# A change to a kernel

A Trainium2 kernel in raw Bass. Each change is traced through the code before it is run; then its result is given, and at the end why.

## The inputs

From the reference program:

~~~python
kernel_name = 'mk_decoder_postln_d1_seqx_r4_9bbc1a'
~~~

The reference program's inputs, by name, type and shape:

~~~text
x: float32 [8, 256, 512]
ctx_512: float32 [8, 256, 128]
L0_attn_Wq: float32 [512, 512]
L0_attn_Wk: float32 [512, 128]
L0_attn_Wv: float32 [512, 128]
L0_attn_Wo: float32 [512, 512]
L0_xattn_Wq: float32 [512, 512]
L0_xattn_Wkv_expand: float32 [1024, 128]
L0_xattn_Wout: float32 [512, 512]
L0_ffn_amp_w: float32 [512, 512]
L0_ffn_amp_b: float32 [512]
L0_ffn_ph_w: float32 [512, 512]
L0_ffn_ph_b: float32 [512]
L0_ffn_ent_w: float32 [2, 512, 2048]
L0_ffn_ent_b: float32 [2, 2048]
L0_ffn_ent_pw: float32 [2, 2048, 512]
L0_ffn_ent_pb: float32 [2, 512]
L0_ffn_path_w: float32 [2, 2, 512, 512]
L0_ffn_path_b: float32 [2, 2, 512]
L0_ffn_phase: float32 [2, 2, 512]
L0_ffn_ln3_g: float32 [2, 512]
L0_ffn_ln3_b: float32 [2, 512]
L0_ffn_ln4_g: float32 [2, 512]
L0_ffn_ln4_b: float32 [2, 512]
~~~

## The kernel

This version passes the check below. Parts that the changes do not touch are left out, as marked.

~~~python
from contextlib import ExitStack
import concourse.bass as bass
from concourse import mybir
F32 = mybir.dt.float32
F32R = mybir.dt.float32r
BF16 = mybir.dt.bfloat16
ALU = mybir.AluOpType
ACT = mybir.ActivationFunctionType
AX = mybir.AxisListType
P = 128
B, S, D = 8, 256, 512
L = 128
NH, HD = 16, 32
NKV = 4
KT = D // P
TT = S // P
HG = P // HD
NG = NH // HG
EW = 4 * D
ET = EW // P
NL, NP = 2, 2
BT = 4
NB = B * S // (BT * P)
# ... lines 24 to 28 left out
N_COLS = 2 * KT + 2 * (2 * NL - 1) * KT + NL * KT
# ... lines 30 to 42 left out
    def __init__(self, full, drained, s_hi=None):
        self.full, self.drained = full + [s_hi], drained + [None]
# ... lines 45 to 47 left out
        self.at = {}
        self.ring = 0
    def after(self, it=0):
# ... lines 51 to 59 left out
        self.at[name] = (bank, self.count[bank])
    def take_hi(self, name):
        self.take(("hi", name), len(self.full) - 1)
    def bank(self, name):
        return self.at[name][0]
    def value(self, it, name):
        bank, k = self.at[name]
        return it * self.per[bank] + (self.base[bank] + k)
    def begin(self, eng):
        for sem in self.full + self.drained:
# ... lines 70 to 73 left out
        self.eng, self.plan, self.it = eng, plan, it
# ... lines 75 to 80 left out
    def wait_drained(self, name):
        self.eng.wait_ge(self.plan.drained[self.plan.bank(name)], self.plan.value(self.it, name))
    def filled(self, name, ins):
        ins.then_inc(self.plan.full[self.plan.bank(name)], 1)
    def drain(self, name, ins):
        ins.then_inc(self.plan.drained[self.plan.bank(name)], 1)
def wait_alone(eng, sem, value, s_passed):
    eng.wait_ge(sem, value)
    eng.sem_inc(s_passed, 1)
def split_products(t, out, lhs, rhs, kts, first=True, last=True):
# ... lines 91 to 95 left out
def build(nc, A):
    with ExitStack() as whole:
        def sem(name):
            return whole.enter_context(nc.semaphore(name))
        def sb(ctx, name, shape, dt=F32):
            return ctx.enter_context(nc.sbuf_tensor(name, shape, dt))
        banks = [whole.enter_context(nc.psum_tensor(f"bank{i}", [P, 512], F32)) for i in range(8)]
# ... lines 103 to 107 left out
        s_const, s_passed = sem("s_const"), sem("s_passed")
# ... lines 109 to 135 left out
    def __init__(self, before, own, after, base, r=None, stride=0, last=False):
        self.last = last
        self.before, self.own, self.after = before, own, after
# ... lines 139 to 144 left out
    def groups(self, first, per=1, off=0):
# ... lines 146 to 159 left out
        own, after = self.own, self.after
# ... lines 161 to 221 left out
        i, bank = self.slot[name], R_BANKS[self.at[name][0]]
# ... lines 223 to 238 left out
        self.full, self.drained, self.s_hi = full, drained, s_hi
# ... lines 240 to 256 left out
    def count(self, at, hi_at, name, bank=None):
# ... lines 258 to 262 left out
        at[name] = n, self.made[n]
# ... lines 264 to 267 left out
        bank, n = t.at[name]
        return n if t.r is None else t.r * t.per[bank] + n
    def tile(self, t, name, banks):
        return banks[R_BANKS[t.at[name][0]]]
    def wait_free(self, eng, t, name):
        bank, n = t.at[name]
# ... lines 274 to 288 left out
    def wait_drained(self, eng, t, name):
        eng.wait_ge(self.drained[t.at[name][0]], self.value(t, name))
    def filled(self, t, name, ins):
        ins.then_inc(self.full[t.at[name][0]], 1)
    def drain(self, t, name, ins):
        ins.then_inc(self.drained[t.at[name][0]], 1)
LOADS = 3 * 16
def attention_phase(nc, ctx, sb, sem, A, banks, zone, zone_raw, acc, ident, s_const, s_passed, ffn):
# ... lines 297 to 306 left out
    RR = 3
# ... lines 308 to 325 left out
    pair = raw[:, RR - 1, :, :]
# ... lines 327 to 334 left out
    bias_sums = [bias_sum[:, :], sv[:, :, :, :].rearrange("p b t k -> p (b t k)")]
# ... lines 336 to 338 left out
    xres = sb(ctx, "xres", [P, TT, D])
    stats = sb(ctx, "stats", [P, TT, 6])
    mv = sb(ctx, "mv", [P, TT, 2])
    rstd = sb(ctx, "rstd", [P, TT, 2])
    half = ffn.nhalf[:, 0:1]
    mask = sb(ctx, "mask", [P, S])
    s_fraw = [sem(f"s_fraw{i}") for i in range(RR)]
    s_eb, s_fhi, s_flo, s_fb = sem("s_eb"), sem("s_fhi"), sem("s_flo"), sem("s_fb")
# ... lines 347 to 353 left out
    s_xo = sem("s_xo")
# ... lines 355 to 366 left out
    pr = Products([sem(f"s1_full{i}") for i in range(len(R_BANKS))], [sem(f"s1_drained{i}") for i in range(len(R_BANKS))], sem("s1_hi"))
    pro = Turn(None, None, "self", -1)
    pro.at, pro.hi_at, pro.slot = {}, {}, {}
    for name in PROLOGUE:
        pr.count(pro.at, pro.hi_at, name)
    first = Turn(None, "self", "self", 0)
# ... lines 373 to 377 left out
    flush = Turn("cross", None, None, 2 * B)
    ROUNDS = (B - 2) // 2
    unit_at, unit_turn = 0, {}
# ... lines 381 to 410 left out
    s_wraw = {"w_k": ffn.s_mean, "w_v": ffn.s_wcen, "w_o": ffn.s_col}
# ... lines 412 to 436 left out
    CROSS_PIECES = [("w_ckv", 0, OFF_CKV)] + [("w_cq", c, OFF_CQ + c * D) for c in range(KT)] + [("w_ckv", 1, OFF_CKV + D)] + \
                   [("w_cout", c, OFF_COUT + c * D) for c in range(KT)]
    KEYS, QUERIES, VALUES, OUTPUTS = 1, 1 + KT, 2 + KT, 2 + 2 * KT
# ... lines 440 to 450 left out
    if True:
        def sync(q):
            xT_of = A["xT"].rearrange("(k p) (b s) -> b p k s", p=P, b=B)
            ctx_of = A["ctxT"].rearrange("p (b s) -> b p s", b=B)
            x_of, x1_of, x2_of = (A[n].rearrange("b (t p) d -> b p t d", p=P) for n in ("x", "x1", "x2"))
# ... lines 456 to 470 left out
            def load_gate(g):
                if g < GR:
                    wait_alone(q, s_flo, NL * ET, s_passed)
                    wait_alone(q, s_fb, NL * ET, s_passed)
                else:
                    wait_alone(q, s_glo, g - GR + 1, s_passed)
                w, c = divmod(gate_piece(g), KT)
# ... lines 478 to 485 stand in the diff
                    q.dma_start(A["fd"][l, 0][:, KT, :], bias_sums[l]).then_inc(s_fd[KT], 16)
            def path_index(t):
# ... lines 488 to 648 left out
        def gpsimd(g):
# ... lines 650 to 679 left out
            def body(t):
# ... lines 681 to 725 left out
                for i in range(t.steps()):
# ... lines 727 to 742 left out
                    if t is first and i == 3:
                        for n in LAST_OUTPUTS:
                            piece_lo(n)
                    if i == (0 if t is last_self else 1) and t.after == "cross":
# ... lines 747 to 754 stand in the diff
                links += 1
# ... lines 756 to 776 left out
        def scalar(s):
# ... lines 778 to 787 left out
            def hi(t, name, out, scale=1.0):
                pr.wait_full(s, t, name)
                src = pr.tile(t, name, banks)[:, 0:512 if len(out.shape) == 3 else out.shape[1]]
                if len(out.shape) == 3:
                    src = src.rearrange("p (k s) -> p k s", k=KT)
                s.activation(out, src, ACT.Copy, scale=scale).then_inc(pr.s_hi, 1)
# ... lines 794 to 864 left out
            def body(t):
# ... lines 866 to 872 left out
                def step(i):
                    def exponentials(u):
# ... lines 875 to 879 left out
                        for c, j in enumerate(heads):
                            ins = s.activation(prob[:, u, c * width:(c + 1) * width], banks[u][:, c * width:(c + 1) * width], ACT.Exp,
                                               scale=-1.0, bias=nmax[:, i % 2, qt, j:j + 1], accum_out=den[:, i % 2, qt, j:j + 1])
# ... lines 883 to 898 left out
                for i in range(t.steps()):
# ... lines 900 to 905 left out
                        pr.wait_full(s, t, ("wo", TT - 1))
# ... lines 907 to 924 stand in the diff
            every_turn(s, body)
        def vector(v):
            def weights(first, last):
                for n in range(first, last):
# ... lines 929 to 943 left out
            def lo(t, name, hi, out, scale=1.0):
                pr.wait_hi(v, t, name)
                src = pr.tile(t, name, banks)[:, 0:512 if len(out.shape) == 3 else out.shape[1]]
                if len(out.shape) == 3:
                    src = src.rearrange("p (k s) -> p k s", k=KT)
                pr.drain(t, name, v.scalar_tensor_tensor(out, src, scale, hi.bitcast(F32), ALU.mult, ALU.subtract))
            def projection(t, name):
# ... lines 951 to 967 left out
                elif kind == "sv":
                    pr.wait_full(v, t, name)
                    pr.drain(t, name, v.tensor_copy(vT, pr.tile(t, name, banks)[:, 0:S]))
                    pr.wait_drained(v, t, name)
                    v.sem_inc(s_vT, 1)
                elif kind == "vt":
                    pr.wait_full(v, t, name)
                    pr.drain(t, name, v.tensor_copy(sv[:, t.par, :, :], pr.tile(t, name, banks)[:, 0:S].rearrange("p (t k) -> p t k", t=TT)))
# ... lines 976 to 991 left out
            def add_unit(t, name):
                n = name[1]
                l, chunk, m = n // (ET // 2 * KT), n // KT % (ET // 2), n % KT
                pr.wait_full(v, t, name)
                if chunk == 0:
# ... lines 997 to 1006 stand in the diff
                v.wait_ge(s_hi, 1)
                v.tensor_tensor(xT[:, 0, 1, half, :], xT_raw[:, half, :], xT[:, 0, 0, half, :].bitcast(F32), ALU.subtract).then_inc(s_lo, 1)
# ... lines 1009 to 1013 left out
            def body(t):
                def maxima(i, u):
                    wait_alone(v, s_S, t.groups(i - 1, U, u + 1), s_passed)
                    width, qt = (P, 0) if u == 0 else (S, 1)
                    for c, j in enumerate(range(HG) if u == 0 else range(2 * (u - 1), 2 * u)):
                        scored = banks[u][:, c * width:(c + 1) * width]
                        ins = v.tensor_tensor_reduce(scored, scored, mask[:, S - width:S], scale=-1.0, scalar=3e38, op0=ALU.add, op1=ALU.min,
                                                     accum_out=nmax[:, i % 2, qt, j:j + 1])
# ... lines 1022 to 1067 left out
                for i in range(t.steps()):
                    step(i)
# ... lines 1070 to 1078 stand in the diff
                    weights(*split_at(t, i, True))
                    for name in t.fillers(i):
# ... lines 1081 to 1084 left out
                        elif name[0] not in GATES:
                            projection(t, name)
                    if ready and i == t.steps() - 1:
                        normalise(*ready)
# ... lines 1089 to 1099 stand in the diff
            every_turn(v, body)
        def tensor(t_):
# ... lines 1102 to 1126 left out
            def fused(t, name):
                n = name[1]
                chunk, m = n // KT, n % KT
# ... lines 1130 to 1301 left out
        for bank in S_BANKS:
            pr.wait_all(t, bank)
    def stored(q):
        wait_alone(q, s_xo, flush.lin(16), s_passed)
# ... lines 1306 to 1310 left out
def gate_products(t, bank, gates, xT, gate, m):
    off = {"amp": OFF_AMP, "ph": OFF_PH}[gate]
    return split_products(t, bank[:, :].rearrange("p (a s) -> p a s", a=2), lambda h, c: gates[:, h, off + c * D + m * P:off + c * D + (m + 1) * P],
# ... lines 1314 to 1324 stand in the diff
    first, last = b == 0, b == NB - 1
    turned = [("xt", i) for i in range(BT)]
    order = [("z0", n) for n in range(KT)]
    order += [("c", 0), ("a", 0)] if first else [] if last else turned
    order += [("z1", n) for n in range(KT)]
# ... lines 1330 to 1336 stand in the diff
        self.A, self.s_passed = A, s_passed
        small = sb(whole, "cols", [P, N_COLS + KT + TURNED * KT + 1])
        self.cols, self.path_bias = small[:, 0:N_COLS], small[:, N_COLS:N_COLS + KT]
        self.row_mean, self.eps = small[:, N_COLS + KT:N_COLS + KT + TURNED * KT], small[:, N_COLS + KT + TURNED * KT:]
        self.half_ampb = sb(whole, "half_ampb", [P, KT])
        self.ones = sb(whole, "ones", [P, P])
        self.nhalf = sb(whole, "nhalf", [P, BT])
# ... lines 1344 to 1353 left out
        self.xb = [xb0, sb(over, "xb1", [P, BT, D])]
# ... lines 1355 to 1357 left out
        self.stage_raw = [raw0, raw1, raw2, raw0]
        bias = sb(over, "stage_bias", [P, 4, D])
        self.y = sb(over, "y", [P, BT, D])
        self.sum_hi = sb(over, "sum_hi", [P, BT * P], F32R)
        self.root = sb(over, "root", [P, BT * P])
        self.sum_lo = sb(over, "sum_lo", [P, BT * P], F32R)
        self.inverse = sb(over, "inverse", [P, BT * P])
# ... lines 1365 to 1367 left out
        self.rstd = sb(over, "rstd3", [P, BT, 2])
        self.centres = sb(over, "centres", [P, BT])
        self.c = sb(over, "c", [P, TURNED, KT])
        self.c_sum = sb(over, "c_sum", [P, 1])
        self.var2, self.rstd2 = sb(over, "var2", [P, BT]), sb(over, "rstd2", [P, BT])
# ... lines 1373 to 1379 stand in the diff
        self.s_wraw = [sem(f"s3_wraw{i}") for i in range(LAYERS)]
        self.s_mean, self.s_wcen, self.s_col = sem("s3_mean"), sem("s3_wcen"), sem("s3_col")
        self.s_id, self.s_whi, self.s_wlo = sem("s3_id"), sem("s3_whi"), sem("s3_wlo")
        self.s_sums, self.s_pbias = sem("s3_sums"), sem("s3_pbias")
        self.s_c = sem("s3_const")
        self.s_xb0 = sem("s3_x2")
        self.s_xb = [sem("s3_xb0"), sem("s3_xb1")]
        self.s_u, self.s_sin = sem("s3_u"), sem("s3_sin")
        self.s_h0 = sem("s3_h0")
        self.s_h0hi, self.s_h0lo = sem("s3_h0hi"), sem("s3_h0lo")
# ... lines 1390 to 1394 left out
    def gain(self, s, k):
        c = 2 * KT + 2 * KT * s + k
        return self.cols[:, c:c + 1]
    def shift(self, s, k):
        c = 2 * KT + 2 * KT * s + KT + k
        return self.cols[:, c:c + 1]
# ... lines 1401 to 1407 left out
    def load_second_input(self, q):
        x2_of = self.A["x2"].rearrange("(n b) (t p) d -> n p (b t) d", p=P, b=BT // TT)
# ... lines 1410 to 1428 left out
    def h0_hi(self, s, m, n):
        s.wait_ge(self.s_h0, n)
        s.activation(self.hT[:, 0, m, :], self.wave[:, m % 2, :], ACT.Copy, scale=SQRT_HALF).then_inc(self.s_h0hi, 1)
    def h0(self, v, m, n):
        v.wait_ge(self.s_sin, n)
# ... lines 1434 to 1506 stand in the diff
            ins.then_inc(self.s_wlo, 1)
    def column(self, s, what):
        return 16 + 3 * s + {"sum": 1, "total": 2, "centred": 3}[what]
    def column_sum(self, v, s, bank):
        own = self.path_bias if s == 1 else self.cols[:, N_COLS - (NL - s // 2) * KT:N_COLS - (NL - s // 2 - 1) * KT]
        if s == 1:
            v.wait_ge(self.s_pbias, 16 * NL)
        ins = v.tensor_tensor(self.c[:, s, :], bank[:, 0:KT], own, ALU.add)
        ins.then_inc(self.s_col, 1)
    def column_centred(self, v, s, bank):
        v.tensor_reduce(self.c_sum[:, :], bank[:, 0:KT], AX.X, ALU.add).then_inc(self.s_col, 1)
        v.wait_ge(self.s_col, self.column(s, "total"))
        v.scalar_tensor_tensor(self.c[:, s, :], self.c_sum[:, 0:1].broadcast_to([P, KT]), -1.0 / D, self.c[:, s, :], ALU.mult, ALU.add).then_inc(self.s_col, 1)
        v.wait_ge(self.s_col, self.column(s, "centred"))
    def last_column(self):
        return self.column(TURNED, "sum")
def ffn_phase(sem, A, banks, zone, ident, s_passed, ffn, scores_free, stored):
    gate_w = zone[:, :].rearrange("p (h c) -> p h c", h=2)
    W, xb, xT, hT, y = ffn.W, ffn.xb, ffn.xT, ffn.hT, ffn.y
# ... lines 1526 to 1532 stand in the diff
    s_cen, s_sum, s_shift, s_scaled = sem("s3_cen"), sem("s3_sum"), sem("s3_shift"), sem("s3_scaled")
    s_fin = sem("s3_fin")
    s_out = sem("s3_out")
    full = [sem(f"s3_full{i}") for i in range(8)]
    drained = [sem(f"s3_drained{i}") for i in range(8)]
# ... lines 1538 to 1556 left out
    if True:
        def sync(q):
            x2_of = A["x2"].rearrange("(n b) (t p) d -> n p (b t) d", p=P, b=BT // TT)
            wait_alone(q, ffn.s_col, ffn.column(2, "sum"), s_passed)
            ffn.load_second_input(q)
# ... lines 1562 to 1582 stand in the diff
                    m = b * LN + number[b][u]
                    wait_alone(g, s_agg, m, s_passed)
                    g.tensor_scalar(rstd[:, i, 0:1], mv[:, i, 1:2], EPS, None, ALU.add).then_inc(s_var, 1)
                    g.wait_ge(s_var, m)
                    g.tensor_tensor(rstd[:, i, 1:2], rstd[:, i, 0:1], nhalf[:, 0:1], ALU.pow).then_inc(s_rstd, 1)
                def add_residual(i):
                    wait_alone(g, s_scaled, i + 1, s_passed)
                    g.tensor_tensor(y[:, i, :], y[:, i, :], xb[b % 2][:, i, :], ALU.add).then_inc(s_sum, 1)
# ... lines 1591 to 1610 stand in the diff
                k.wait_full(("xt", i))
                bank = banks[k.plan.bank(("xt", i))][:, :].rearrange("p (k s) -> p k s", k=KT)
                s.activation(xT[:, i // TT, 0, :, i % TT * P:(i % TT + 1) * P], bank, ACT.Copy).then_inc(s_hi, 1)
            def gates(k, block):
                for m in range(KT):
# ... lines 1616 to 1623 left out
                    k.drain(("amp", m), ffn.amplitude(s, m, banks[k.plan.bank(("amp", m))]))
                    ffn.h0_hi(s, m, n)
            ffn.stage_hi(s, 2)
            ffn.stage_hi(s, 3)
# ... lines 1628 to 1637 stand in the diff
                    for i in range(BT):
# ... lines 1639 to 1648 stand in the diff
                    s.activation(root[:, :], banks[plan.bank(("s", s_))][:, :], ACT.Abs_reciprocal_sqrt, bias=ffn.eps, scale=1.0 / D).then_inc(s_za, 1)
                    s.wait_ge(s_za, step_of(SCALAR_STEPS, b, s_, "root"))
                    s.activation(newton, root[:, :], ACT.Square).then_inc(s_za, 1)
# ... lines 1652 to 1660 stand in the diff
                    for i in range(BT):
                        x2T_hi(k, i)
                if not last:
# ... lines 1664 to 1673 left out
        def vector(v):
            def x2T_lo(k, i, n):
                v.wait_ge(s_hi, n)
                bank = banks[k.plan.bank(("xt", i))][:, :].rearrange("p (k s) -> p k s", k=KT)
                half, at = xT[:, i // TT, :, :, :], slice(i % TT * P, (i % TT + 1) * P)
                k.drain(("xt", i), v.tensor_tensor(half[:, 1, :, at], bank, half[:, 0, :, at].bitcast(F32), ALU.subtract))
# ... lines 1680 to 1686 stand in the diff
                    k.wait_full(("c", s_))
                    ffn.column_sum(v, s_, banks[plan.bank(("c", s_))])
                    v.wait_ge(ffn.s_col, ffn.column(s_, "sum"))
                    v.sem_inc(drained[plan.bank(("c", s_))], 1)
                def column_centred(s_):
                    k.wait_full(("a", s_))
                    ffn.column_centred(v, s_, banks[plan.bank(("a", s_))])
                    v.sem_inc(drained[plan.bank(("a", s_))], 1)
                def turned_out(s_, j):
                    bank = banks[plan.bank((f"z{s_}", j))][:, :]
                    k.wait_full((f"z{s_}", j))
                    if s_ == 0:
# ... lines 1699 to 1715 stand in the diff
                    k.drain(("s", s_), v.scalar_tensor_tensor(newton, banks[plan.bank(("s", s_))][:, :], D * EPS, newton, ALU.add, ALU.mult))
                    k.wait_drained(("s", s_))
                    v.sem_inc(s_zv, 1)
                    v.scalar_tensor_tensor(inverse[:, :], newton, -3.0 * D, root[:, :], ALU.add, ALU.mult).then_inc(s_zv, 1)
# ... lines 1720 to 1725 left out
                def normalise(u, s_done):
                    i = u % BT
                    v.wait_ge(s_rstd, b * LN + number[b][u])
                    v.tensor_scalar(y[:, i, :], y[:, i, :], mv[:, i, 0:1], rstd[:, i, 1:2], ALU.subtract, ALU.mult).then_inc(s_done, 1)
# ... lines 1730 to 1736 stand in the diff
                        finish(i - 1)
                    if i > 1 and not last:
                        normalise(BT + i - 2, s_fin)
                    k.wait_drained(("mm", i))
# ... lines 1741 to 1744 left out
                def centre(i):
                    v.wait_ge(s_agg, b * LN + number[b][i])
                    v.scalar_tensor_tensor(y[:, i, :], y[:, i, :], mv[:, i, 0:1], lng[:, :], ALU.subtract, ALU.mult).then_inc(s_cen, 1)
                def finish(i):
# ... lines 1749 to 1756 left out
                    v.scalar_tensor_tensor(y[:, i, :], y[:, i, :], rstd[:, i, 1:2], xb[b % 2][:, i, :], ALU.mult, ALU.add).then_inc(s_sum, 1)
# ... lines 1758 to 1782 stand in the diff
                        column_centred(2)
                    inverse_of(s_)
                    if b == 0 and s_ == 0:
                        column_centred(1)
# ... lines 1787 to 1816 left out
        def tensor(t):
            def x2T(k, i, b):
                k.wait_free(("xt", i))
                for c in range(KT):
                    ins = t.transpose(banks[k.plan.bank(("xt", i))][:, c * P:(c + 1) * P], xb[b % 2][:, i, c * P:(c + 1) * P], ident[:, :])
                k.filled(("xt", i), ins)
            def gate(k, name, m):
                k.wait_free((name, m))
# ... lines 1825 to 1831 stand in the diff
                                           start=c == 0 and a == 0 and h == 0, stop=c == KT - 1 and h == 1, skip_group_check=True)
                        return ins
                    if b == 0:
                        t.wait_ge(ffn.s_wlo, KT * s_ + c + 1)
                    if s_ == 0:
                        t.wait_ge(s_h0lo, b * KT + (c + 1))
                    else:
                        t.wait_ge(s_za, step_of(SCALAR_STEPS, b, s_ - 1, f"hi{c}"))
                    if s_ > 0 and c < KT - 1:
                        for n in range(KT):
# ... lines 1842 to 1847 stand in the diff
                        return
                    if s_ > 0:
                        t.wait_ge(s_zv, step_of(VECTOR_STEPS, b, s_ - 1, f"lo{c}"))
                    for n in range(KT):
                        if c == 0:
                            k.wait_free((f"z{s_}", n))
                        ins = products(n, ((0, 0), (1, 0), (0, 1)))
                        if c == KT - 1:
                            k.filled((f"z{s_}", n), ins)
                def last_layer(i, c, parts):
                    for h, a in parts:
                        ins = t.matmul(banks[plan.bank(("mm", i))][:, :], hT[:, h, c, i * P:(i + 1) * P], W[TURNED][:, a, c * D:(c + 1) * D],
                                       start=c == 0 and h == 0 and a == 0, stop=c == KT - 1 and h == 1, skip_group_check=True)
                    return ins
# ... lines 1862 to 1870 stand in the diff
                    bank, part = banks[plan.bank(("c", s_))], ffn.partials[s_]
                    if s_ == TURNED:
                        ins = t.matmul(bank[:, :], ffn.ones[:, :], part, start=True, stop=True)
                    else:
                        for n in range(KT):
                            ins = t.matmul(bank[:, n:n + 1], part[:, n * P:(n + 1) * P], ffn.ones[:, 0:1], start=n == 0, stop=n == KT - 1, skip_group_check=True)
                    k.filled(("c", s_), ins)
                def column_total(s_):
                    t.wait_ge(ffn.s_col, ffn.column(s_, "sum"))
                    k.wait_free(("a", s_))
                    k.filled(("a", s_), t.matmul(banks[plan.bank(("a", s_))][:, 0:KT], ffn.ones[:, :], ffn.c[:, s_, :], start=True, stop=True))
                def sum_of_squares(s_):
                    t.wait_ge(s_za, step_of(SCALAR_STEPS, b, s_, "sum"))
                    k.wait_free(("s", s_))
                    bank = banks[plan.bank(("s", s_))]
                    t.matmul(bank[:, :], ffn.ones_r[:, :], sum_hi[:, :], start=True, stop=False, skip_group_check=True)
                    t.wait_ge(s_zv, step_of(VECTOR_STEPS, b, s_, "rest"))
                    k.filled(("s", s_), t.matmul(bank[:, :], ffn.ones_r[:, :], sum_lo[:, :], start=False, stop=True, skip_group_check=True))
                def second_moments():
                    t.wait_ge(s_zv, step_of(VECTOR_STEPS, b, TURNED - 1, "total"))
                    k.wait_free(("m", 0))
                    bank = banks[plan.bank(("m", 0))]
                    for i in range(BT):
                        ins = t.matmul(bank[:, i:i + 1], squares[0][:, i * P:(i + 1) * P], ffn.ones[:, 0:1], start=i == 0, stop=i == BT - 1, skip_group_check=True)
                    k.filled(("m", 0), ins)
                def second_input():
                    t.wait_ge(s_xb[(b + 1) % 2], 16 * ((b + 1) // 2 + (b + 1) % 2))
                    for i in range(BT):
                        x2T(k, i, b + 1)
                for c in range(KT):
# ... lines 1901 to 1903 left out
                    if b == 0 and c == 1:
                        column_total(0)
                    if 0 < b and not last and c == 1:
                        second_input()
# ... lines 1908 to 1928 stand in the diff
                    t.wait_ge(ffn.s_wlo, KT * LAYERS)
                for c in range(KT):
                    t.wait_ge(s_za, step_of(SCALAR_STEPS, b, TURNED - 1, f"hi{c}"))
# ... lines 1932 to 1935 left out
                for c in range(KT):
                    t.wait_ge(s_zv, step_of(VECTOR_STEPS, b, TURNED - 1, f"lo{c}"))
                    for i in (0, 1):
# ... lines 1939 to 1951 stand in the diff
                        k.wait_drained(("xt", i))
# ... lines 1953 to 1993 left out
def kernel(**inputs):
# ... lines 1995 to 1998 left out
    A = {n: nc.dram_tensor(f"in_{n}", v.shape, mybir.dt.from_np(v.dtype), kind="ExternalInput").ap() for n, v in arrays.items()}
    A["out"] = nc.dram_tensor("out", (B, S, D), F32, kind="ExternalOutput").ap()
    for n, shape in (("x1", (B, S, D)), ("x2", (B, S, D)), ("fd", (NL, 2, P, KT + 1, D)), ("mod", (NL, NP, KT, P)), ("path_bias", (NL, D))):
        A[n] = nc.dram_tensor(n, shape, F32, kind="Internal").ap()
# ... lines 2003 to 2005 left out
~~~

## The check

Each version is built for the chip and then run in the instruction-level simulator with its race detector on. The run must end, and the outputs must be finite and agree with the reference within bounds. A version can fail by a data race, a semaphore race, a deadlock, NaN or inf, wrong values, a read of memory that it has not written, or a refusal by the build. The simulator fills memory that was never written with NaN and refuses most reads of bytes that still belong to an earlier tile.

## Change 1, to the kernel above

~~~diff
--- before.py
+++ after.py
@@ -478,8 +478,7 @@
                 q.dma_start(gate_raw[:, g % GR, :], A["gate_w"][w, c * P:(c + 1) * P, :]).then_inc(s_graw[g % GR], 16)
             def sum_out(t, n):
                 l, m = n // (ET // 2 * KT), n % KT
-                pr.wait_drained(q, t, ("fu", n))
-                q.sem_inc(s_passed, 1)
+                wait_alone(q, ffn.s_wcen, ffn.prepared(f"centred{2 * l}", m), s_passed)
                 q.dma_start(A["fd"][l, 0][:, m, :], acc[:, m, :]).then_inc(s_fd[m], 16)
                 if m == KT - 1:
                     wait_alone(q, s_fb, ET * (l + 1), s_passed)
@@ -747,8 +746,6 @@
                         split_ctx()
                     if t is last_cross and i == NG - 1:
                         ffn.residual_of_path(g, 1, ident)
-                    if t is flush and i == 0:
-                        ffn.bias_partials(g, 1)
             links = 0
             def link(ins):
                 nonlocal links
@@ -907,18 +904,16 @@
                     weights(*split_at(t, i, False))
                     if t is last_cross and i == NG - 1:
                         s.preload_act_table_set("silu_and_others")
-                        ffn.means(s, 0)
                     if t is flush and i == 0:
                         s.wait_ge(s_kst, last_cross.lin(2 * LOADS, LOADS * (B + 2) - 2 * LOADS * B))
                         ffn.wait_columns(s)
                         gate(0)
                         ffn.stage_hi(s, 0)
                         gate(1)
-                        ffn.means(s, 1)
+                        ffn.means(s)
                     if t is flush and i == 1:
                         gate(2)
                         ffn.stage_hi(s, 1)
-                        ffn.means(s, 2)
                         gate(3)
                         for u in range(TT):
                             pr.wait_full(s, t, ("wout", u))
@@ -997,10 +992,24 @@
                     if l:
                         v.wait_ge(s_fd[m], 16 * l)
                     ins = v.tensor_copy(acc[:, m, :], pr.tile(t, name, banks)[:, :])
+                elif chunk < ET // 2 - 1:
+                    pr.wait_drained(v, unit_turn[n - KT], ("fu", n - KT))
+                    ins = v.tensor_tensor(acc[:, m, :], pr.tile(t, name, banks)[:, :], acc[:, m, :], ALU.add)
                 else:
                     pr.wait_drained(v, unit_turn[n - KT], ("fu", n - KT))
-                    ins = v.tensor_tensor(acc[:, m, :], pr.tile(t, name, banks)[:, :], acc[:, m, :], ALU.add)
+                    ins = v.tensor_tensor_reduce(acc[:, m, :], pr.tile(t, name, banks)[:, :], acc[:, m, :], scale=1.0, scalar=0.0, op0=ALU.add, op1=ALU.add,
+                                                 accum_out=ffn.row_mean[:, m:m + 1])
                 pr.drain(t, name, ins)
+                if chunk == ET // 2 - 1:
+                    pr.wait_drained(v, t, name)
+                    if l == 1:
+                        v.wait_ge(s_fb, NL * ET)
+                        if m:
+                            v.wait_ge(ffn.s_wcen, ffn.prepared("part2", m - 1))
+                        else:
+                            v.wait_ge(ffn.s_cols, 16)
+                        v.scalar_tensor_tensor(bias_sums[l], acc[:, m, :], ffn.shift(1, m), bias_sums[l], ALU.mult, ALU.add).then_inc(ffn.s_wcen, 1)
+                    v.scalar_tensor_tensor(acc[:, m, :], ffn.row_mean[:, m:m + 1].broadcast_to([P, D]), -1.0 / D, acc[:, m, :], ALU.mult, ALU.add).then_inc(ffn.s_wcen, 1)
             weights(0, KEYS)
             H = KT // 2
             for half, s_hi, s_lo in ((slice(0, H), s_x0h, s_x0l), (slice(H, KT), s_x0, s_xs)):
@@ -1070,9 +1079,8 @@
                     if t is flush and i == 1:
                         ffn.stage_lo(v, 0)
                         gate(1)
-                        ffn.centre(v, 1)
+                        ffn.centre(v)
                         gate(2)
-                        ffn.stage_lo(v, 1)
                     if ready and not (t is last_self and i == 2):
                         normalise(*ready)
                         ready = None
@@ -1089,11 +1097,10 @@
                     weights(*split_at(t, i, False))
                     if t is flush and i == 0:
                         ffn.half_columns(v)
-                        ffn.centre(v, 0)
+                        ffn.bias_partials(v, 1)
                         gate(0)
                     if t is flush and i == 1:
-                        ffn.bias_partials_of_second(v)
-                        ffn.centre(v, 2)
+                        ffn.stage_lo(v, 1)
                         gate(3)
                         v.wait_ge(s_os, t.lin(NG))
                         v.wait_ge(s_fd[KT], 16 * NL)
@@ -1314,11 +1321,10 @@
                           lambda h, c: xT[:, :, h, c, :], range(KT))
 LAYERS = 2 * NL
 TURNED = LAYERS - 1
-_SCALAR = ("hi0", "sq0", "sq1", "sq2", "sq3", "hi1", "hi2", "hi3", "sum", "root", "square")
-_VECTOR = ("z0", "z1", "z2", "z3", "lo0", "pair", "total", "lo1", "rest", "lo2", "lo3", "newton", "inverse")
-SCALAR_STEPS = (_SCALAR, _SCALAR, ("hi0", "sq0", "hi1", "hi2", "hi3", "sq1", "sq2", "sq3"))
-VECTOR_STEPS = (_VECTOR, _VECTOR, ("z0", "z1", "z2", "z3", "lo0", "lo1", "lo2", "lo3", "pair", "total", "mean"))
-POOL_STEPS = (("pair",), ("pair",), ("pair", "rstd"))
+_SCALAR = ("hi0", "sq0", "sq1", "hi1", "sq2", "sq3", "hi2", "hi3", "sum", "root", "square")
+_VECTOR = ("lo0", "lo1", "half", "pair", "total", "lo2", "rest", "lo3", "newton", "inverse")
+SCALAR_STEPS = (_SCALAR, _SCALAR, ("hi0", "hi1", "sq0", "hi2", "hi3", "sq1", "sq2", "sq3"))
+VECTOR_STEPS = (_VECTOR, _VECTOR, ("lo0", "lo1", "lo2", "lo3", "half", "pair", "total", "mean"))
 def step_of(steps, b, s, name):
     return b * sum(map(len, steps)) + sum(map(len, steps[:s])) + steps[s].index(name) + 1
 def ffn_order(b):
@@ -1330,7 +1336,7 @@
     order += [("c", 1), ("s", 0), ("a", 1), ("c", 2)] if first else [("s", 0)]
     order += [("z2", n) for n in range(KT)]
     order += [("a", 2), ("s", 1), ("c", 3)] if first else [("s", 1)]
-    order += [("mm", 0), ("mm", 1), ("m", 0)] + (turned if first else []) + [("mm", 2), ("mm", 3)]
+    order += [("mm", 0), ("mm", 1), ("mm", 2), ("m", 0)] + (turned if first else []) + [("mm", 3)]
     return order + ([] if last else [(w, m) for m in range(KT) for w in ("ph", "amp")])
 class FeedForward:
     def __init__(self, whole, over, sb, sem, A, zone, xb0, s_passed):
@@ -1373,7 +1379,6 @@
         self.squares = [self.amp[:, 0, :], self.amp[:, 1, :], self.wave[:, 0, :], self.wave[:, 1, :]]
         self.sums = self.xb[1][:, 0:NL, :]
         self.partials = {0: self.xb[1][:, 0, :], 1: self.xb[1][:, 2, :], 2: self.xb[1][:, 1, :], 3: bias[:, 0, :]}
-        self.scaled = {1: self.xb[1][:, 3, :], 3: bias[:, 1, :]}
         self.last_bias, self.newton = bias[:, 2, :], bias[:, 3, :]
         self.s_ln = sem("s3_ln")
         self.s_cols, self.s_half = sem("s3_cols"), sem("s3_half")
@@ -1434,73 +1439,65 @@
         v.scalar_tensor_tensor(self.wave[:, m % 2, :], self.amp[:, m % 2, :], 1.0, self.wave[:, m % 2, :], ALU.add, ALU.mult).then_inc(self.s_h0, 1)
         v.wait_ge(self.s_h0hi, n)
         v.scalar_tensor_tensor(self.hT[:, 1, m, :], self.wave[:, m % 2, :], SQRT_HALF, self.hT[:, 0, m, :].bitcast(F32), ALU.mult, ALU.subtract).then_inc(self.s_h0lo, 1)
-    def pool_step(self, n, c, what):
-        return (n // 2) * 11 + {"id": c + 1, "scaled": 5 if c == 0 else 4 + 2 * c, "summed": 5 + 2 * c}[what]
+    def prepared(self, what, c):
+        if what in ("part2", "centred2"):
+            return 16 + KT + 2 * c + 1 + ("part2", "centred2").index(what)
+        return 16 + {"centred0": 0, "part1": 3 * KT, "centred1": 4 * KT, "part3": 5 * KT}[what] + c + 1
+    def mean_of(self, c):
+        return 16 + c + 1
     def residual_of_path(self, g, n, ident):
         g.wait_ge(self.s_wraw[n], 32)
         for c in range(KT):
             own = self.stage_raw[n][:, c, c * P:(c + 1) * P]
             g.tensor_tensor(own, own, ident[:, :], ALU.add).then_inc(self.s_id, 1)
-    def bias_partials(self, g, n):
-        out, scaled = self.partials[n], self.scaled[n]
-        g.wait_ge(self.s_sums, 16 * NL)
-        g.wait_ge(self.s_cols, 16)
+    def identity_added(self, n, c):
+        return n // 2 * KT + c + 1
+    def bias_partials(self, v, n):
+        out = self.partials[n]
+        v.wait_ge(self.s_cols, 16)
+        if n == 1:
+            v.wait_ge(self.s_sums, 16 * NL)
         for c in range(KT):
-            g.wait_ge(self.s_id, self.pool_step(n, c, "id") if c == 0 else self.pool_step(n, c - 1, "summed"))
-            g.tensor_scalar(scaled if c else out, self.stage_raw[n][:, c, :], self.shift(n - 1, c), None, ALU.mult).then_inc(self.s_id, 1)
+            v.wait_ge(self.s_id, self.identity_added(n, c))
+            own, shift = self.stage_raw[n][:, c, :], self.shift(n - 1, c)
+            if c == 0:
+                ins = v.tensor_scalar(out, own, shift, None, ALU.mult)
+            else:
+                v.wait_ge(self.s_wcen, self.prepared(f"part{n}", c - 1))
+                ins = v.scalar_tensor_tensor(out, own, shift, out, ALU.mult, ALU.add)
+            ins.then_inc(self.s_wcen, 1)
+    def means(self, s):
+        for c in range(KT):
+            s.wait_ge(self.s_id, self.identity_added(1, c))
             if c:
-                g.wait_ge(self.s_id, self.pool_step(n, c, "scaled"))
-                g.tensor_tensor(out, out, scaled, ALU.add).then_inc(self.s_id, 1)
-    def bias_partials_of_second(self, v):
-        out = self.partials[2]
-        v.wait_ge(self.s_wraw[2], 32)
-        v.wait_ge(self.s_sums, 16 * NL)
+                s.wait_ge(self.s_mean, self.mean_of(c - 1))
+            s.activation(self.root[:, :], self.stage_raw[1][:, c, :], ACT.Copy, scale=1.0 / D,
+                         accum_out=self.row_mean[:, c:c + 1]).then_inc(self.s_mean, 1)
+    def centre(self, v):
         for c in range(KT):
-            if c:
-                v.wait_ge(self.s_wcen, self.centred("partial", c - 1))
-            v.scalar_tensor_tensor(out, self.stage_raw[2][:, c, :], self.shift(1, c), out, ALU.mult, ALU.add).then_inc(self.s_wcen, 1)
-    def centred(self, what, c):
-        return 16 + KT * (0, 1, "partial", 2).index(what) + c + 1
-    def mean_of(self, n, c):
-        return 16 + KT * n + c + 1
-    def means(self, s, n):
-        s.wait_ge(self.s_wraw[n], 32)
-        for c in range(KT):
-            if n == 1:
-                s.wait_ge(self.s_id, self.pool_step(n, c, "id"))
-            at = n * KT + c
-            if at:
-                s.wait_ge(self.s_mean, self.mean_of(n, c) - 1)
-            s.activation(self.root[:, :], self.stage_raw[n][:, c, :], ACT.Copy, scale=1.0 / D,
-                         accum_out=self.row_mean[:, at:at + 1]).then_inc(self.s_mean, 1)
-    def centre(self, v, n):
-        for c in range(KT):
-            at = n * KT + c
-            own, mean = self.stage_raw[n][:, c, :], self.row_mean[:, at:at + 1]
-            v.wait_ge(self.s_mean, self.mean_of(n, c))
-            if n == 0:
-                ins = v.tensor_scalar(own, own, mean, None, ALU.subtract)
-            else:
-                if n == 1:
-                    v.wait_ge(self.s_id, self.pool_step(n, c, "scaled"))
-                ins = v.tensor_scalar(own, own, mean, self.gain(n - 1, c), ALU.subtract, ALU.mult)
-            ins.then_inc(self.s_wcen, 1)
+            own = self.stage_raw[1][:, c, :]
+            v.wait_ge(self.s_mean, self.mean_of(c))
+            v.tensor_scalar(own, own, self.row_mean[:, c:c + 1], self.gain(0, c), ALU.subtract, ALU.mult).then_inc(self.s_wcen, 1)
     def stage_hi(self, s, n):
+        if n != 1:
+            s.wait_ge(self.s_wraw[n], 32)
         for c in range(KT):
             out, raw = self.W[n][:, 0, c * D:(c + 1) * D], self.stage_raw[n][:, c, :]
-            if n < TURNED:
-                s.wait_ge(self.s_wcen, self.centred(n, c))
+            if n == 1:
+                s.wait_ge(self.s_wcen, self.prepared("centred1", c))
+            if n == 3:
+                s.wait_ge(self.s_id, self.identity_added(n, c))
+            if n < 2:
                 ins = s.activation(out, raw, ACT.Copy)
             else:
-                s.wait_ge(self.s_id, self.pool_step(n, c, "id"))
                 ins = s.activation(out, raw, ACT.Copy, scale=self.gain(n - 1, c))
             ins.then_inc(self.s_whi, 1)
-    def stage_lo(self, v, n):
-        for c in range(KT):
+    def stage_lo(self, v, n, pieces=range(KT)):
+        for c in pieces:
             at = slice(c * D, (c + 1) * D)
             hi, lo, raw = self.W[n][:, 0, at].bitcast(F32), self.W[n][:, 1, at], self.stage_raw[n][:, c, :]
             v.wait_ge(self.s_whi, n * KT + c + 1)
-            if n < TURNED:
+            if n < 2:
                 ins = v.tensor_tensor(lo, raw, hi, ALU.subtract)
             else:
                 ins = v.scalar_tensor_tensor(lo, raw, self.gain(n - 1, c), hi, ALU.mult, ALU.subtract)
@@ -1526,7 +1523,7 @@
     lng, lnb, stats, mv, rstd, nhalf, centres = ffn.lng, ffn.lnb, ffn.stats, ffn.mv, ffn.rstd, ffn.nhalf, ffn.centres
     squares, sum_hi, sum_lo, root, inverse, newton = ffn.squares, ffn.sum_hi, ffn.sum_lo, ffn.root, ffn.inverse, ffn.newton
     s_h0lo, s_xb = ffn.s_h0lo, ffn.s_xb
-    s_za, s_zv, s_zp = sem("s3_z_scalar"), sem("s3_z_vector"), sem("s3_z_pool")
+    s_za, s_zv, s_r2 = sem("s3_z_scalar"), sem("s3_z_vector"), sem("s3_rstd2")
     s_hi = sem("s3_hi")
     s_bn, s_agg, s_var, s_rstd = sem("s3_bn"), sem("s3_agg"), sem("s3_var"), sem("s3_rstd")
     s_res = sem("s3_res")
@@ -1562,21 +1559,24 @@
             out = A["out"].rearrange("b (t p) d -> (b t) p d", p=P)
             for b in range(NB):
                 for i in range(BT):
+                    if i == BT - 1 and b + 2 < NB:
+                        if b + 2 == NB - 1:
+                            stored(q)
+                        wait_alone(q, s_sum, b * BT + BT, s_passed)
+                        q.dma_start(xb[b % 2][:, :, :], x2_of[b + 2]).then_inc(s_xb[b % 2], 16)
                     wait_alone(q, s_fin, b * BT + (i + 1), s_passed)
                     q.dma_start(out[b * BT + i], y[:, i, :]).then_inc(s_out, 16)
-                if b + 2 == NB - 1:
-                    stored(q)
-                if b + 2 < NB:
-                    q.dma_start(xb[b % 2][:, :, :], x2_of[b + 2]).then_inc(s_xb[b % 2], 16)
             q.wait_ge(s_out, 16 * NB * BT + 1)
         def gpsimd(g):
             def residual(b, i, half):
                 at = slice(half * D // 2, (half + 1) * D // 2)
                 g.tensor_tensor(xb[b % 2][:, i, at], xb[b % 2][:, i, at], lnb[:, at], ALU.add).then_inc(s_res, 1)
             ffn.residual_of_path(g, 3, ident)
-            ffn.bias_partials(g, 3)
             g.wait_ge(ffn.s_ln, 32)
             g.wait_ge(ffn.s_xb0, 16)
+            g.wait_ge(s_h0lo, 1)
+            for n in range(2 * BT):
+                residual(0, *divmod(n, 2))
             def body(b, plan, last):
                 def rstd_of(u):
                     i = u % BT
@@ -1591,20 +1591,17 @@
                 def shift_of(i):
                     g.wait_ge(s_rstd, b * LN + number[b][BT + i])
                     g.tensor_scalar(centres[:, i:i + 1], mv[:, i, 0:1], rstd[:, i, 1:2], -1.0, ALU.mult, ALU.mult).then_inc(s_shift, 1)
-                for s_ in range(TURNED):
-                    wait_alone(g, s_za, step_of(SCALAR_STEPS, b, s_, "sq1"), s_passed)
-                    g.tensor_tensor(squares[0], squares[0], squares[1], ALU.add).then_inc(s_zp, 1)
-                    if s_ < TURNED - 1:
-                        for n in range(BT):
-                            residual(b, *divmod(BT * s_ + n, 2))
                 wait_alone(g, s_zv, step_of(VECTOR_STEPS, b, TURNED - 1, "mean"), s_passed)
-                g.tensor_tensor(ffn.rstd2[:, :], ffn.var2[:, :], nhalf[:, :], ALU.pow).then_inc(s_zp, 1)
+                g.tensor_tensor(ffn.rstd2[:, :], ffn.var2[:, :], nhalf[:, :], ALU.pow).then_inc(s_r2, 1)
                 for u in norms[b]:
                     rstd_of(u)
                     if last and u < BY_GPSIMD:
                         add_residual(u)
                     if last and u >= BT:
                         shift_of(u - BT)
+                if not last:
+                    for n in range(2 * BT):
+                        residual(b + 1, *divmod(n, 2))
             every_block(g, body)
         def scalar(s):
             def x2T_hi(k, i):
@@ -1628,10 +1625,10 @@
             def body(b, plan, last):
                 k = Banks(s, plan, 0)
                 def hi(s_, j):
-                    s.wait_ge(s_zv, step_of(VECTOR_STEPS, b, s_, f"z{j}"))
+                    k.wait_drained((f"z{s_}", j))
                     s.activation(hT[:, 0, j, :], y[:, j, :], ACT.Identity, bias=ffn.c[:, s_, j:j + 1]).then_inc(s_za, 1)
                 def square(s_, j):
-                    s.wait_ge(s_zv, step_of(VECTOR_STEPS, b, s_, f"z{j}"))
+                    k.wait_drained((f"z{s_}", j))
                     s.activation(squares[j], y[:, j, :], ACT.Square, bias=ffn.c[:, s_, j:j + 1]).then_inc(s_za, 1)
                 s.preload_act_table_set("abs_reciprocal_sqrt_and_small")
                 if 0 < b and not last:
@@ -1639,10 +1636,13 @@
                         x2T_hi(k, i)
                 for s_ in range(TURNED - 1):
                     hi(s_, 0)
-                    for j in range(KT):
-                        square(s_, j)
-                    for j in range(1, KT):
-                        hi(s_, j)
+                    square(s_, 0)
+                    square(s_, 1)
+                    hi(s_, 1)
+                    square(s_, 2)
+                    square(s_, 3)
+                    hi(s_, 2)
+                    hi(s_, 3)
                     s.wait_ge(s_zv, step_of(VECTOR_STEPS, b, s_, "total"))
                     s.activation(sum_hi[:, :], squares[0], ACT.Copy).then_inc(s_za, 1)
                     k.wait_full(("s", s_))
@@ -1652,9 +1652,10 @@
                 if not last:
                     s.preload_act_table_set("silu_and_others")
                 hi(TURNED - 1, 0)
+                hi(TURNED - 1, 1)
                 square(TURNED - 1, 0)
-                for j in range(1, KT):
-                    hi(TURNED - 1, j)
+                hi(TURNED - 1, 2)
+                hi(TURNED - 1, 3)
                 for j in range(1, KT):
                     square(TURNED - 1, j)
                 if b == 0:
@@ -1680,7 +1681,6 @@
             def h0(k, block, m):
                 k.wait_drained(("amp", m))
                 ffn.h0(v, m, block * KT + (m + 1))
-            ffn.stage_lo(v, 2)
             def body(b, plan, last):
                 k = Banks(v, plan, 0)
                 def column_sum(s_):
@@ -1699,17 +1699,16 @@
                         ins = v.tensor_copy(y[:, j, :], bank)
                     else:
                         ins = v.scalar_tensor_tensor(y[:, j, :], bank, -0.5 / D, inverse[:, :], ALU.mult, ALU.mult)
-                    ins.then_inc(s_zv, 1)
-                    v.wait_ge(s_zv, step_of(VECTOR_STEPS, b, s_, f"z{j}"))
-                    v.sem_inc(drained[plan.bank((f"z{s_}", j))], 1)
+                    k.drain((f"z{s_}", j), ins)
                 def lo(s_, j):
                     v.wait_ge(s_za, step_of(SCALAR_STEPS, b, s_, f"hi{j}"))
                     v.scalar_tensor_tensor(hT[:, 1, j, :], y[:, j, :], ffn.c[:, s_, j:j + 1], hT[:, 0, j, :].bitcast(F32), ALU.add, ALU.subtract).then_inc(s_zv, 1)
                 def sum_of_squares(s_):
+                    v.wait_ge(s_za, step_of(SCALAR_STEPS, b, s_, "sq1"))
+                    v.tensor_tensor(squares[0], squares[0], squares[1], ALU.add).then_inc(s_zv, 1)
                     v.wait_ge(s_za, step_of(SCALAR_STEPS, b, s_, "sq3"))
                     v.tensor_tensor(squares[2], squares[2], squares[3], ALU.add).then_inc(s_zv, 1)
                     v.wait_ge(s_zv, step_of(VECTOR_STEPS, b, s_, "pair"))
-                    v.wait_ge(s_zp, step_of(POOL_STEPS, b, s_, "pair"))
                     v.tensor_tensor(squares[0], squares[0], squares[2], ALU.add).then_inc(s_zv, 1)
                 def inverse_of(s_):
                     v.wait_ge(s_za, step_of(SCALAR_STEPS, b, s_, "square"))
@@ -1730,7 +1729,7 @@
                 def unit(i):
                     k.wait_full(("mm", i))
                     if i == 0:
-                        v.wait_ge(s_zp, step_of(POOL_STEPS, b, TURNED - 1, "rstd"))
+                        v.wait_ge(s_r2, b + 1)
                         v.wait_ge(s_za, step_of(SCALAR_STEPS, b, TURNED - 1, "sq3"))
                     k.drain(("mm", i), v.scalar_tensor_tensor(y[:, i, :], banks[plan.bank(("mm", i))][:, :], ffn.rstd2[:, i:i + 1], ffn.last_bias, ALU.mult, ALU.add))
                     if i >= 1 and not last:
@@ -1758,25 +1757,30 @@
                     v.wait_ge(s_sum, n)
                     statistics(BT + i)
                 if b == 0:
+                    ffn.stage_lo(v, 2)
+                    column_sum(0)
+                    ffn.bias_partials(v, 3)
+                    column_centred(0)
                     stored(v)
-                    column_sum(0)
-                    column_centred(0)
                     v.tensor_copy(ffn.ones_r[:, :], ffn.ones[:, :])
-                    ffn.stage_lo(v, 3)
                 elif not last:
                     for i in range(BT):
                         x2T_lo(k, i, b * BT + (i + 1))
                 v.wait_ge(s_out, b * (16 * BT) + 1)
                 for s_ in range(TURNED - 1):
-                    for j in range(KT):
-                        turned_out(s_, j)
+                    turned_out(s_, 0)
+                    turned_out(s_, 1)
                     lo(s_, 0)
+                    turned_out(s_, 2)
+                    turned_out(s_, 3)
+                    lo(s_, 1)
                     sum_of_squares(s_)
-                    lo(s_, 1)
+                    lo(s_, 2)
                     v.wait_ge(s_za, step_of(SCALAR_STEPS, b, s_, "sum"))
                     v.tensor_tensor(sum_lo[:, :], squares[0], sum_hi[:, :].bitcast(F32), ALU.subtract).then_inc(s_zv, 1)
-                    lo(s_, 2)
                     lo(s_, 3)
+                    if b == 0:
+                        ffn.stage_lo(v, 3, range(2 * s_, 2 * s_ + 2))
                     if b == 0 and s_ == 0:
                         column_sum(1)
                     if b == 0 and s_ == 1:
@@ -1825,7 +1829,7 @@
                 k.filled((name, m), gate_products(t, banks[k.plan.bank((name, m))], gate_w, xT, name, m))
             def body(b, plan, last):
                 k = Banks(t, plan, 0)
-                def turned_pass(s_, c):
+                def turned_pass(s_, c, between=None):
                     def products(n, parts):
                         for a, h in parts:
                             ins = t.matmul(banks[plan.bank((f"z{s_}", n))][:, :], W[s_][:, a, c * D + n * P:c * D + (n + 1) * P], hT[:, h, c, :],
@@ -1842,6 +1846,8 @@
                             if c == 0:
                                 k.wait_free((f"z{s_}", n))
                             products(n, ((0, 0), (1, 0)))
+                            if n == 1 and between:
+                                between()
                         t.wait_ge(s_zv, step_of(VECTOR_STEPS, b, s_ - 1, f"lo{c}"))
                         for n in range(KT):
                             products(n, ((0, 1),))
@@ -1862,9 +1868,7 @@
                 def column_sum(s_):
                     t.wait_ge(ffn.s_c, 4)
                     if s_ in (1, 3):
-                        t.wait_ge(ffn.s_id, ffn.pool_step(s_, KT - 1, "summed"))
-                    elif s_ == 2:
-                        t.wait_ge(ffn.s_wcen, ffn.centred("partial", KT - 1))
+                        t.wait_ge(ffn.s_wcen, ffn.prepared(f"part{s_}", KT - 1))
                     else:
                         t.wait_ge(ffn.s_sums, 16 * NL)
                     k.wait_free(("c", s_))
@@ -1908,21 +1912,16 @@
                 if b == 0:
                     scores_free(t)
                 for c in range(KT):
-                    turned_pass(1, c)
+                    turned_pass(1, c, (lambda: sum_of_squares(0)) if c == 2 else None)
                     if b == 0 and c == 0:
                         column_sum(1)
-                    if c == 1:
-                        sum_of_squares(0)
-                        if b == 0:
-                            column_total(1)
                     if b == 0 and c == 2:
+                        column_total(1)
                         column_sum(2)
                 for c in range(KT):
-                    turned_pass(2, c)
+                    turned_pass(2, c, (lambda: sum_of_squares(1)) if c == 2 else None)
                     if b == 0 and c == 0:
                         column_total(2)
-                    if c == 1:
-                        sum_of_squares(1)
                     if b == 0 and c == 2:
                         column_sum(3)
                 if b == 0:
@@ -1939,13 +1938,14 @@
                         ins = last_layer(i, c, ((1, 0),))
                         if c == KT - 1:
                             k.filled(("mm", i), ins)
-                second_moments()
-                if b == 0:
-                    second_input()
                 for i in (2, 3):
+                    if i == 3 and b == 0:
+                        second_input()
                     k.wait_free(("mm", i))
                     for c in range(KT):
                         ins = last_layer(i, c, ((0, 0), (0, 1), (1, 0)))
+                        if i == 2 and c == 0:
+                            second_moments()
                     k.filled(("mm", i), ins)
                 if not last:
                     for i in range(BT):
~~~

### Trace

1. The diff, hunk by hunk.
- `sum_out` waits on `ffn.s_wcen` instead of the drain.
- gpsimd drops `bias_partials(g, 1)`.
- scalar drops `means` of 0 and 2.
- `add_unit` gains an `accum_out` into `row_mean`, a `part2` add into `bias_sums[1]`, and in-place centring of `acc`.
- flush: vector gets `bias_partials(v, 1)`, one `centre`, and a later `stage_lo(v, 1)`.
- Step tables are rewritten and `ffn_order` moves `mm2`.
- `scaled` goes. `prepared`, `identity_added`, `means`, `centre` and the stage functions are rewritten.
- `s_zp` becomes `s_r2`.
- sync reloads `xb` before the last store. gpsimd does the residual of block b+1 early.
- scalar and vector orders change; `turned_out` uses `k.drain`.
- tensor puts `sum_of_squares` inside pass c = 2 and `second_moments` inside `mm2`.

2. `s_wcen` numbering. `s_wraw` gives this semaphore 16 from the `w_v` DMA. Vector then adds centred0 at 17..20; part2/centred2 at 21,22 up to 27,28; part1 at 29..32; centred1 at 33..36; part3 at 37..40. `prepared("part2", 3)` is 16+4+6+1 = 27 and `prepared("centred1", 0)` is 33. Vector's order (units, flush i = 0, flush i = 1, block 0) is that order, so every later increment comes from one engine in sequence.

3. `add_unit`. Is the row sum read before it lands? `pr.drain(t, name, ins)` then `pr.wait_drained(v, t, name)` precede the centring. The reduce reads one PSUM and one SBUF operand and has the call form of `maxima`. For l = 1 `part2` reads uncentred `acc`, then centring overwrites it, as the removed `bias_partials_of_second` preceded `centre(v, 2)`. Overwriting `acc` for l = 1 still needs `v.wait_ge(s_fd[m], 16 * l)`.

4. `bias_sums[1]` is stored by sync after `centred2` of m = 3 (28), which follows part2 of m = 3 (27), and after `s_fb`. The loaded `sums[1]` is `partials[2]`, so tensor's column sum 2 waiting only `s_sums` is complete.

5. Can the new waits `s_fb >= NL * ET` and `s_cols >= 16` stall? Sync blocks in `sum_out` behind vector, so a `cols` load queued after it would deadlock. The issue of that load and the increments of `s_fb` are left out; `cols` lives in `whole`, which permits an early load. Open, without evidence of a fault.

6. Shared `row_mean` columns 0..3. Could scalar's `means` overwrite a value vector has yet to read? Scalar reaches it in flush i = 0 after `ffn.wait_columns(s)` and gate work. Vector's centring sits several steps earlier in its program, before `half_columns(v)`. What `wait_columns` waits on is left out, so this rests on those later handshakes.

7. Stage algebra. Stage 0 and 2 arrive centred. Stage 1 gets mean and gain in `centre`. Stage 2 now gets its gain in `stage_hi` and `stage_lo` (`n < 2` is the plain branch), and stage 3 is as before. `s_id` is now 1..4 for path 1 and 5..8 for path 3, matching `n // 2 * KT + c + 1`. Reads of `stage_raw[0]` and `[2]` follow `s_wraw[n] >= 32`, and `stage_lo` follows `s_whi`.

8. Flush partials. `bias_partials(v, 1)` writes `xb[1][:, 2, :]` after `s_sums`, the wait that gpsimd had. Vector now waits for `s_sums` before gate(0) rather than through `centre` at i = 1. Whether the sums load needs vector's step 1 lies in omitted lines.

9. Step tables. Scalar code emits hi0 sq0 sq1 hi1 sq2 sq3 hi2 hi3 sum root square: 11, equal to the table. Vector emits lo0 lo1 half pair total lo2 rest lo3 newton inverse: 10, equal. The last scalar pass emits hi0 hi1 sq0 hi2 hi3 sq1 sq2 sq3, equal. `pair` as a wait also covers `half`, an earlier increment of the same engine.

10. `lo(s_, j)` no longer has a vector wait on y. It waits `hi{j}`, and scalar waited `k.wait_drained((f"z{s_}", j))`, so the read of y is ordered through scalar.

11. Does `sum_of_squares(0)` inside pass 1, c = 2 lock? Tensor waits `sum` and `rest`. Rest needs total, lo2 and the scalar copy, and those need only z0 drains and hi2/hi3. No tensor work past that point is needed. Take order is c1, s0, a1, c2, matching `ffn_order`; pass 2 gives a2, s1, c3. `column_centred(1)` follows `inverse_of(0)`, and tensor then issues `column_total(1)` after lo2, already done.

12. `mm2` and `m0`. Tensor takes mm2, then m0, then for block 0 the four xt, then mm3: the new list. m0 is another bank, so the group of mm2 stays intact across it. `unit(0)` waits `s_r2 >= b + 1`, which follows m0; m0 is filled before anything waits for mm3.

13. Early residuals. `residual(b + 1, ...)` changes `xb[(b+1)%2]`: could transposes still read it? For b = 0 `second_input` comes before mm3, and gpsimd's `rstd_of` loop waits `s_agg` for the unit of mm3. For b = 1, 2 the transposes are in pass 0. For block 0 itself, `g.wait_ge(s_h0lo, 1)` implies a gate that contracted all four tiles of xT, hence every transpose. Counts of `s_res` stay 8 a block in the same order.

14. Early reload. `wait_alone(q, s_sum, b * BT + BT, ...)` at b = 0 needs 4, at b = 1 needs 8. In blocks other than the last only `finish` is seen to add, after its read of `xb[b % 2]`. Tensor's `s_xb` targets are 16, 16, 32: correct for loads of blocks 1, 2, 3.

15. `column_sum(0)` and `column_centred(0)` now precede `stored(v)`, writing `ffn.c` and `c_sum` in `over`. Does that overlay a buffer a store still reads? The layout is omitted. `bias[:, 0]` was already written by gpsimd without that wait; `c` is newly unguarded, an open risk.

16. Weighing. The visible counts, bank orders and values agree, and no certain failure appears. The riskiest visible access, the early residual into `xb`, is closed by the `s_agg` waits of `rstd_of` and by `g.wait_ge(s_h0lo, 1)`. What remains are hidden load orders, chiefly `s_cols` and the overlay under `c`. A pass is forecast.

Verdict before the run: it passes the check (chance of passing: 71 in 100).

### Result

The version failed with a data race.

~~~text
RaceCondition: Single-core race (core 0)
WRITE(c) without proper synchronization with prior op READ(xres) that updates s_xo to 256, but this WRITE only waited on s_xo >= 240. The prior op is SDMA packets on HWDGE queue of SP (qSPDynamicHW) engines 0,1,2,3,4,5,6,7,8,9,10,11,12,13,14,15 (#448 on engine 0).
Prior Instruction I-1075 :  SP DMACopy out=[dt.float32@x2_set+917504:[[512, 128], [65536, 2], [1, 512]]] in=[dt.float32@xres_set:[[1024, 128], [512, 2], [1, 512]]] queue=qSPDynamicHW mode=Copy oob_is_err=True cce_op=AluOpType.bypass single_packet=False ant_dge_precooked=True  update:S[s_xo]+=16
Current Instruction I-6340 : DVE TensorTensor wait:S[s3_full4]>=2 out=[dt.float32@c_set:[[12, 128], [1, 4]]] in=[dt.float32@bank4_set:[[512, 128], [1, 4]], dt.float32@cols_set+32:[[57, 128], [1, 4]]] op=AluOpType.add  update:S[s3_col]++1
~~~

## Trying a fix

Step 15 names it: `column_sum(0)` is the DVE write of `c` (I-6340), covered only for `s_xo` >= 240. The last `x2` store (I-1075), raising `s_xo` to 256, still reads `xres`. `stored(v)` must precede that write and the newly moved `bias_partials(v, 3)`.

~~~diff
--- before.py
+++ after.py
@@ -1759,8 +1759,8 @@
                 if b == 0:
                     ffn.stage_lo(v, 2)
+                    stored(v)
                     column_sum(0)
                     ffn.bias_partials(v, 3)
                     column_centred(0)
-                    stored(v)
                     v.tensor_copy(ffn.ones_r[:, :], ffn.ones[:, :])
                 elif not last:
~~~

Vector now passes the store's wait before writing `c`, the partial in `bias` or `c_sum`, as the passing kernel did for the columns. The wait needs only the attention stores, so no new cycle is expected, and no count or bank order changes. The residual risk lies behind the first fault: the early reload and residuals, the moved `mm2`, and overlays in omitted lines. They look sound where printed, so a pass is likelier. Chance of passing: 80 in 100.

The patched version passed the check.

The run confirms that the earlier `stored(v)` cures the race; the patched version was not run on a chip. It takes back only this part of the change: `stored(v)` again stands ahead of `column_sum(0)`, and the rest of the diff stays. That `stored(v)` "must precede" `bias_partials(v, 3)` is not shown: gpsimd wrote that partial with no `s_xo` wait in its printed lines. "The wait needs only the attention stores" rests in part on left-out lines: the wait on `s_xo` in `stored` is printed, the code that increments `s_xo` is not.

## Why change 1 failed

A compute engine's write to bytes that an earlier DMA reads has to be ordered after that DMA is complete, here by a wait, its own or another engine's, for the full completion increment; the Trainium skill's DMA page says that only the full increment shows that all the data has landed. Before the change `stored(v)`, directly ahead of `column_sum(0)`, gave vector that order. The matmul wait in `column_sum` does not replace it: the message finds the write ordered only after `s_xo` >= 240, while the last store raises `s_xo` to 256. A chip could therefore store overwritten bytes into `x2`; not run.

The trace in hindsight. Step 15 visited the right place. It asked whether `c` overlays "a buffer a store still reads" and left the question as an open risk; step 16 then forecast a pass. Step 16 was also wrong to call the early residual into `xb` the riskiest visible access: the write of `c`, whose printed guard had been removed, was riskier. Its comfort, that "`bias[:, 0]` was already written by gpsimd without that wait", shows nothing about `c`: a different tensor in `over` may lie on different bytes.

The exact overlap of `c` and `xres` is not printed, but the moved wait was a strong warning. `stored` waits on `s_xo`, which the attention phase owns, and is handed to `ffn_phase` for vector to call. The diff lifted two calls that write `c` over it and added no other wait on `s_xo` there. `column_sum` waits `k.wait_full(("c", s_))`, and nothing in its printed lines concerns the store, so the lost order could be suspected from the diff.

Step 1 reduced this move to "scalar and vector orders change", which left the crossed guard unnamed until step 15.

To carry over. When a change moves writes ahead of a wait that guards overlaid SBUF, name for each moved write which remaining wait still orders it after the earlier phase's DMA reads. An unguarded write to a neighbouring tensor of the overlay does not answer that.
